# A change to a kernel

A Trainium2 kernel in Tile. Each change is traced through the code before it is run; then its result is given, and at the end why.

## The inputs

From the reference program:

~~~python
kernel_name = 'mk_xattn_ffn_d1_seqx_r2_db2d44'
~~~

The reference program's inputs, by name, type and shape:

~~~text
x: float32 [32, 512, 512]
ctx_1024: float32 [32, 512, 512]
L0_xattn_Wq: float32 [512, 512]
L0_xattn_bq: float32 [512]
L0_xattn_Wk: float32 [512, 512]
L0_xattn_bk: float32 [512]
L0_xattn_Wv: float32 [512, 512]
L0_xattn_bv: float32 [512]
L0_ffn_gate_weight: float32 [8, 512]
L0_ffn_ln_gamma: float32 [512]
L0_ffn_ln_beta: float32 [512]
L0_ffn_wi: float32 [8, 512, 2048]
L0_ffn_wo: float32 [8, 2048, 512]
L0_ffn_conf_w1: float32 [256, 512]
L0_ffn_conf_b1: float32 [256]
L0_ffn_conf_w2: float32 [1, 256]
L0_ffn_conf_b2: float32 [1]
L0_ffn_comp_w: float32 [1, 512]
L0_ffn_comp_b: float32 [1]
~~~

## The kernel

This version passes the check below. Parts that the changes do not touch are left out, as marked.

~~~python
import heapq
from contextlib import ExitStack
import numpy as np
import concourse.bass as bass
import concourse.tile as tile
from concourse import mybir
from concourse._compat import with_exitstack
from concourse.masks import make_identity
F32 = mybir.dt.float32
I32 = mybir.dt.int32
AF = mybir.ActivationFunctionType
ALU = mybir.AluOpType
AX = mybir.AxisListType
P = 128
B, S, D = 32, 512, 512
E, I = 8, 2048
CAP = 1024
TC = S // P
DC = D // P
IC = I // P
EPS = 1e-5
FILTER0 = float(np.exp(4.5j * np.arctan(np.log(1e-10))).real)
UNFILLED = float(1 << 20)
# ... lines 24 to 71 left out
def _bc(ap, shape):
    return ap.to_broadcast(shape)
@with_exitstack
def tile_xattn_ffn(ctx: ExitStack, tc: tile.TileContext, a: dict, gain: float):
# ... lines 76 to 78 left out
    const = ctx.enter_context(tc.tile_pool(name="const", bufs=1))
    dram = ctx.enter_context(tc.tile_pool(name="dram", bufs=1, space=bass.MemoryType.DRAM))
    tokbuf = dram.tile([n_tok, D], F32, name="tokbuf")
    meta = [dram.tile([n_slot, 3], I32, name=f"meta{t}") for t in range(TC)]
    ident = const.tile([P, P], F32, name="ident")
    make_identity(nc, ident)
    gamma = const.tile([P, DC], F32, name="gamma")
    nc.sync.dma_start(gamma, a["gamma"])
    beta = const.tile([P, DC], F32, name="beta")
# ... lines 88 to 90 left out
class Timeline:
    def __init__(self):
        self.heap, self.count = [], 0
    def at(self, t, f, *args):
        heapq.heappush(self.heap, (t, self.count, f, args))
        self.count += 1
    def steps(self, t, dt, gen):
        def step():
            for _ in gen:
                yield dt
        self.at(t, step)
    def run(self):
        while self.heap:
            t, _, f, args = heapq.heappop(self.heap)
            more = f if hasattr(f, "__next__") else f(*args)
            if f is not next and hasattr(more, "__next__"):
                wait = next(more, None)
                if wait is not None:
                    self.at(t + wait, more)
def in_order(tc, first):
    last = {}
    for ins in list(tc.nc.cur_bb.bb.instructions)[first:]:
        prev = last.get(ins.engine)
        if prev is not None:
            tc.add_manual_dep(
                ins, prev,
                mybir.DependencyInfo(mybir.DependencyClass.NoSync, mybir.DependencyReason.DATA),
                reason="planned order",
            )
        last[ins.engine] = ins.name
def rsqrt(nc, pool, x, n, name, most, tag):
    y = pool.tile([P, n], F32, tag=f"rs_y{tag}", bufs=1 + (tag == "n"), name=f"rs_{name}", padded_shape=[P, most])
    bits = pool.tile([P, n], I32, tag=f"rs_i{tag}", bufs=1 + (tag == "n"), name=f"rsi_{name}", padded_shape=[P, most])
# ... lines 124 to 127 left out
    t = pool.tile([P, n], F32, tag=f"rs_t{tag}", bufs=1 + (tag == "n"), name=f"rst_{name}", padded_shape=[P, most])
    for _ in range(3):
# ... lines 130 to 135 left out
def exp(nc, pool, x, n, name, most):
    tile1 = lambda tag, dt: pool.tile([P, n], dt, tag=tag, name=f"{tag}_{name}", padded_shape=[P, most], bufs=1)
# ... lines 138 to 159 left out
def attention_and_routing(tc, a, gain, ident, gamma, beta, tokbuf, meta):
# ... lines 161 to 164 left out
    H = TC // 2
    HS = S // 2
    Q = P // DC
# ... lines 168 to 170 left out
    ROW = 57.5
# ... lines 172 to 174 left out
    with ExitStack() as es:
        pool = lambda name, bufs, **kw: es.enter_context(tc.tile_pool(name=name, bufs=bufs, **kw))
# ... lines 177 to 196 left out
        tt = nc.vector.tensor_tensor
        tok_rows = lambda ap: ap.rearrange("(t p) d -> p t d", p=P)
        rows = lambda ap: ap.rearrange("(c p) n -> p c n", p=P)
        def onward(ap):
            return ap.rearrange("(h w p) d -> w p h d", h=H, p=P)[0]
        def behind(b, ap, h, t, store=False, add=False):
            at_row = bass.IndirectOffsetOnAxis(ap=back[:, b, h : h + 1], axis=0)
            return nc.gpsimd.indirect_dma_start(
                out=ap if store else t,
                out_offset=at_row if store else None,
                in_=t if store else ap,
                in_offset=None if store else at_row,
                bounds_check=n_tok - 1,
                oob_is_err=False,
                **({"compute_op": ALU.add} if add else {}),
            )
        w = [{} for _ in range(B)]
        nmean, vsum, fac, off = (wp.tile([P, B, TC], F32, name=n) for n in ("nmean", "vsum", "fac", "off"))
        wave = wp.tile([P, TC], F32, name="wave")
        fwd = fwdp.tile([P, TC, P], F32, name="fwd")
        fwdq = fwdp.tile([P, 1 + H, 2 * P], F32, name="fwdq")
        inv = wp.tile([P, TC, P], F32, name="inv")
        wt = {n: wtp.tile([P, DC, D], F32, name=f"w{n}") for n in "kvq"}
        bias = wp.tile([P, 3, 2, 2], F32, name="bias")
        signs = wp.tile([P, 4, 1, 2, 2], F32, name="signs")
        plain = {}
        gate = wp.tile([P, DC, Q], F32, name="gate")
        four = wp.tile([P, E], F32, name="four")
        ones = wp.tile([P, P], F32, name="ones")
        tri = [wp.tile([P, P], F32, name=f"tri{way}") for way in range(2)]
        iota8 = wp.tile([P, TC, E], F32, name="iota8")
        iota8m = wp.tile([P, TC, E], F32, name="iota8m")
        entry = wp.tile([P, B, TC, 3], I32, name="entry")
        back = wp.tile([P, B, H], I32, name="back")
        empty = wp.tile([P, E * CAP // P, 3], I32, name="empty")
        before = [None] * (B + 1)
        def load_weight(n):
            p, tag = {"k": (resp, "r"), "v": (resp, "r"), "q": (tokp, "tok")}[n]
            plain[n] = p.tile([P, DC, D], F32, tag=tag, name=f"w{n}_plain")
            nc.sync.dma_start(plain[n], rows(a[f"w{n}"]))
        def turn_weight(n, h, copy):
            copy(
                wt[n][:, :, h * HS : (h + 1) * HS].rearrange("p c (f j) -> p c f j", j=2),
                plain[n].rearrange("p c (j h f) -> p c h f j", j=2, h=2)[:, :, h],
            )
        def offsets():
            plain = nyp.tile([P, 3, 4], F32, tag="nym", name="bias_plain", bufs=1)
            with nc.allow_non_contiguous_dma(reason="one row"):
                for i, n in enumerate("qkv"):
                    nc.scalar.dma_start(plain[:, i], a[f"b{n}"].rearrange("o (g f) -> f (o g)", g=4))
            yield 7.5
            for i, by in enumerate((S * FILTER0, S / gain, S / gain)):
                nc.gpsimd.tensor_scalar(
                    bias[:, i], plain[:, i].rearrange("p (j h) -> p h j", j=2), by, None, ALU.mult
# ... lines 251 to 255 left out
        def small_tables():
# ... lines 257 to 276 left out
            before[0] = sm.tile([P, TC + 1, E], F32, tag="before", name="before_0", bufs=2)
            nc.vector.memset(before[0][:, 0, :], 0.0)
        def load_stats(b):
            p, tag = (tokp, "tokT") if b == 1 else (xsp, "xs")
            w[b]["xs"] = p.tile([P, TC, D], F32, tag=tag, name=f"xs_{b}")
            nc.sync.dma_start(w[b]["xs"], tok_rows(x_in[b]))
        def stats(b, t0, t1):
            def sums(t):
                if t == 0:
                    w[b]["total"] = sm.tile([P, TC], F32, tag="total", name=f"total_{b}")
                x = w[b]["xs"][:, t, :]
                nc.scalar.activation(x, x, AF.Identity, accum_out=w[b]["total"][:, t : t + 1])
            def squares(t):
                x = w[b]["xs"][:, t, :]
                nc.scalar.activation(
                    x, x, AF.Square, bias=nmean[:, b, t : t + 1], accum_out=vsum[:, b, t : t + 1]
                )
# ... lines 294 to 297 left out
        def first_stats(b, t):
            if t == 0:
                w[b]["mx"] = sm.tile([P, TC, 2], F32, tag="mv", name=f"mx_{b}")
            mv = w[b]["mx"]
            st = sm.tile([P, 6], F32, tag="bnst", name=f"bx_{b}_{t}")
            nc.vector.bn_stats(st, w[b]["xs"][:, t, :])
            nc.vector.bn_aggr(mv[:, t, :], st)
            if t == TC - 1:
                nc.vector.tensor_scalar(nmean[:, b, :], mv[:, :, 0], -1.0, None, ALU.mult)
                nc.vector.tensor_scalar(vsum[:, b, :], mv[:, :, 1], float(D), None, ALU.mult)
        def factors(b0, b1):
# ... lines 309 to 311 left out
            tile1 = lambda tag: sm.tile([P, n], F32, tag=tag, name=f"{tag}_{b0}", padded_shape=[P, most], bufs=1)
            v, nm = flat(vsum), flat(nmean)
            arg = sm.tile([P, 2 * n], F32, tag="fa", name=f"fa_{b0}", padded_shape=[P, 2 * most], bufs=1)
# ... lines 315 to 347 left out
        def load_x(b):
            w[b]["x"] = inp.tile([P, TC, D], F32, tag="x", name=f"x_{b}")
            nc.sync.dma_start(w[b]["x"], tok_rows(x_in[b]))
        def load_ctx(b):
            w[b]["ctx"] = c = inp.tile([P, 2, H, D], F32, tag="ctx", name=f"ctx_{b}")
            nc.sync.dma_start(c[:, 0], onward(ctx_in[b]))
            for h in range(H):
                behind(b, flat_rows(ctx_in), h, c[:, 1, h])
        def minus_ctx(b):
            c = w[b]["ctx"][:, 1]
            nc.scalar.activation(c, c, AF.Copy, scale=-1.0)
        def add_ctx(b, i):
            c = w[b]["ctx"]
            nc.gpsimd.dma_start(c[:, i], onward(ctx_in[b]) if i else c[:, 1], accum_op=ALU.add)
        def add_ctx_now(b, i):
            c, to = w[b]["ctx"], w[b]["qs"]
            tt(to[:, i], c[:, 0], c[:, 1], (ALU.add, ALU.subtract)[i])
        def first_fold(j):
            i, k = j % 2, j // 2
            if j == 0:
                w[0]["cs"] = foldp.tile([P, 2, H, D], F32, tag="cs", name="cs_0")
            tt(w[0]["cs"][:, i, k], w[0]["qs"][:, k, 0], w[0]["qs"][:, k, 1], (ALU.add, ALU.subtract)[i])
        def fold_ctx(b, i):
            if i == 0:
                w[b]["cs"] = foldp.tile([P, 2, H, D], F32, tag="cs", name=f"cs_{b}")
            c = w[b]["ctx"]
            tt(w[b]["cs"][:, i], c[:, :, 0], c[:, :, 1], (ALU.add, ALU.subtract)[i])
        def new_qs(b):
            w[b]["qs"] = foldp.tile([P, 2, H, D], F32, tag="qs", name=f"qs_{b}")
        def minus_x(b):
            new_qs(b)
            nc.scalar.activation(w[b]["qs"][:, 1], w[b]["x"][:, H:TC, :], AF.Copy, scale=-1.0)
        def add_x(b, i):
            to = w[b]["x"][:, H:TC, :] if i else w[b]["qs"][:, 1]
            nc.gpsimd.dma_start(to, w[b]["x"][:, 0:H, :], accum_op=ALU.add)
        def add_x_now(b, i):
            if i == 0 and "qs" not in w[b]:
                new_qs(b)
            x = w[b]["x"]
            to = x[:, H:TC, :] if i else w[b]["qs"][:, 1]
            tt(to, x[:, 0:H, :], x[:, H:TC, :], (ALU.subtract, ALU.add)[i])
        def fold_x(b, i):
            x = w[b]["x"]
            tt(w[b]["qs"][:, 0, i, :], x[:, 2, :], x[:, 3, :], (ALU.add, ALU.subtract)[i])
        def signed_x(b, i):
            nc.scalar.activation(w[b]["qs"][:, 0, i, :], w[b]["x"][:, 3, :], AF.Copy, scale=(1.0, -1.0)[i])
        def add_x_quarters(b):
            nc.gpsimd.dma_start(
                w[b]["qs"][:, 0], w[b]["x"][:, 2:3, :].to_broadcast([P, H, D]), accum_op=ALU.add
            )
        def scale(b, t):
            x = w[b]["x"][:, t, :]
            nc.scalar.activation(
                x, x, AF.Identity, bias=off[:, b, t : t + 1], scale=fac[:, b, t : t + 1]
            )
        def forward(b, tag, t, dt):
            def context(ps, dc):
                for i, to in ((0, 0), (2, 3), (1, 1), (3, 2)):
                    nc.tensor.matmul(
                        ps[:, to * P : (to + 1) * P], w[b]["cs"][:, i // 2, i % 2, dc * P : (dc + 1) * P], fwd[:, i, :],
                        start=True, stop=True,
                    )
# ... lines 410 to 422 left out
            def mm(dc):
                if dc == 0:
                    w[b][tag] = fp.tile([P, DC, S], F32, tag=tag, name=f"{tag}_{b}")
                w[b]["ps", tag, dc] = ps = ps_f.tile([P, S], F32, tag="psf", name=f"ps_{tag}_{b}_{dc}")
                (context if tag == "cf" else query)(ps, dc)
# ... lines 428 to 430 left out
        def project(b, n, c, t0, t1, t_blk):
# ... lines 432 to 435 left out
            def mm(ri):
                if ri == 0:
                    w[b][key] = ps_p.tile([P, 2, D], F32, tag="psp", name=f"pp_{n}_{b}_{c}")
                for dc in range(DC):
                    lo = (c * 2 + ri) * P
                    nc.tensor.matmul(
                        w[b][key][:, ri, :], w[b][f][:, dc, lo : lo + P], wt[n][:, dc, :],
                        start=(dc == 0), stop=(dc == DC - 1),
                    )
            def real_rows():
                w[b]["ny", n] = nyp.tile([1, 2, D], F32, tag="ny", name=f"ny_{n}_{b}", bufs=1)
                nc.scalar.copy(w[b]["ny", n], w[b][key][0:1])
            def real_rows_out():
                if "nyid" not in w[b]:
                    w[b]["nyid"] = dr.tile([3, 2 * D], F32, tag="nyid", name=f"nyid_{b}")
                nc.sync.dma_start(w[b]["nyid"][i : i + 1], w[b]["ny", n].rearrange("o l d -> o (l d)"))
            def halves():
                w[b]["xz", n, c] = xzp.tile([P, 2, HS], F32, tag="xz", name=f"xz_{n}_{b}_{c}")
                nc.scalar.copy(w[b]["xz", n, c][:, ::-1, :], w[b][key][:, :, HS:])
            def block(part, op):
                if ("blk", c) not in w[b]:
                    w[b]["blk", c] = blkp.tile(
                        [P, 3, 4, 2 * P], F32, tag=f"blk{c}", name=f"blk{c}_{b}"
                    )
                tt(blk()[:, part], w[b][key][:, :, 0:HS], w[b]["xz", n, c], op)
# ... lines 461 to 469 left out
        def real_lanes(b, t, t_mul, t_out):
            def back_in():
                w[b]["nyi"] = nyp.tile([P, 3, 2, 2, 2], F32, tag="nyi", name=f"nyi_{b}", bufs=1)
                with nc.allow_non_contiguous_dma(reason="two rows"):
                    nc.sync.dma_start(
                        w[b]["nyi"].rearrange("p n l h j -> p (n l) h j"),
                        w[b]["nyid"].rearrange("n (l h f j) -> f (n l) h j", l=2, h=2, j=2),
                    )
            def times(l, r, to, name):
                m = nyp.tile([P, 4, 2, 2, 2], F32, tag="nymm", name=f"nym_{name}_{b}", bufs=1)
# ... lines 480 to 492 left out
            def multiply():
                lane = w[b]["nyi"]
                nc.gpsimd.tensor_tensor(lane[:, :, 0], lane[:, :, 0], bias, ALU.add)
                yield
                yield from times(lane[:, 0], lane[:, 1], lane[:, 0], "qk")
                w[b]["nyo"] = o = nyp.tile([P, 2, 2, 2], F32, tag="nyo", name=f"nyo_{b}", bufs=1)
                yield from times(lane[:, 0], lane[:, 2], o.rearrange("p l j h -> p l h j"), "v")
            def out_again():
                w[b]["nyod"] = dr.tile([P, 8], F32, tag="nyod", name=f"nyod_{b}")
                nc.sync.dma_start(w[b]["nyod"], w[b]["nyo"].rearrange("p l j h -> p (l j h)"))
            def back():
                with nc.allow_non_contiguous_dma(reason="two rows"):
                    marks["row", b] = nc.sync.dma_start(
                        w[b]["y"][0:1, 0].rearrange("o r (g f) -> o (r g) f", f=P),
                        w[b]["nyod"].rearrange("f x -> x f").unsqueeze(0),
                    )
# ... lines 509 to 512 left out
        def matrix_product(b, c, second):
# ... lines 514 to 519 left out
            ab = [
                prodp.tile([P, 2, 2, 4 * n], F32, tag=tag, name=f"{tag}_{name}")
# ... lines 522 to 546 left out
            w[b]["o", c] = o = blkp.tile([P, 4, 2 * n], F32, tag="prod", name=f"o_{name}", bufs=2)
# ... lines 548 to 553 left out
        def components(b, c):
            if c == 0:
                w[b]["y"] = yp.tile([P, 2, 2, D], F32, tag="y", name=f"y_{b}")
            o5 = w[b]["o", c].rearrange("p (r q) (f j) -> p r q j f", r=2, j=2)
            y5 = w[b]["y"][:, c].rearrange("p r (j h f) -> p r j h f", j=2, h=2)
            tt(y5[:, :, :, 0, :], o5[:, :, 0], o5[:, :, 1], ALU.add)
            yield
            tt(y5[:, 0, :, 1, :], o5[:, 1, 0], o5[:, 1, 1], ALU.subtract)
            tt(y5[:, 1, :, 1, :], o5[:, 0, 1], o5[:, 0, 0], ALU.subtract)
            yield
        def inverse(b, c):
            for ri in range(2):
                w[b]["ps", c, ri] = ps = ps_f.tile([P, D], F32, tag="psf", name=f"back_{b}_{c}_{ri}")
                nc.tensor.matmul(ps, inv[:, 2 * c + ri, :], w[b]["y"][:, c, ri, :], start=True, stop=True)
        def sines(b, c):
            if c == 0:
                w[b]["r"] = resp.tile([P, TC, D], F32, tag="r", name=f"r_{b}")
            w[b]["si", c] = si = w[b]["r"][:, 2, :] if c == 0 else w[b]["y"][:, 1, 0, :]
            nc.scalar.copy(si, w[b]["ps", c, 1])
        def part(b, c, i):
            co, si = w[b]["ps", c, 0], w[b]["si", c]
            if c == 0:
                tt(w[b]["r"][:, i, :], co, si, (ALU.add, ALU.subtract)[i])
            else:
                w[b]["odd"] = w[b]["y"][:, 0]
                tt(w[b]["odd"][:, i, :], *((si, co) if i else (co, si)), (ALU.add, ALU.subtract)[i])
        def upper(b):
            tt(w[b]["r"][:, H:TC, :], w[b]["r"][:, 0:H, :], w[b]["odd"], ALU.subtract)
        def lower(b, now=False):
            r = w[b]["r"][:, 0:H, :]
            if now:
                tt(r, r, w[b]["odd"], ALU.add)
            else:
                nc.gpsimd.dma_start(r, w[b]["odd"], accum_op=ALU.add)
        def add_input(b, way):
            r = w[b]["r"]
            if way:
                for h in range(H):
                    behind(b, flat_rows(x_in), h, r[:, 2 * h + 1], add=True)
            else:
                nc.gpsimd.dma_start(r[:, 0::2, :], onward(x_in[b]), accum_op=ALU.add)
        def sums(b):
            if "sum" not in w[b]:
                w[b]["sum"] = sm.tile([P, TC], F32, tag="sum", name=f"sum_{b}")
            return w[b]["sum"]
        def sum_up(b, t):
            r = w[b]["r"][:, t, :]
            nc.scalar.activation(r, r, AF.Identity, accum_out=sums(b)[:, t : t + 1])
        def add_odd(b, t):
            r = w[b]["r"][:, t, :]
            nc.vector.scalar_tensor_tensor(
                r, r, 1.0, w[b]["odd"][:, t % 2, :], ALU.mult, (ALU.add, ALU.subtract)[t // 2],
                accum_out=sums(b)[:, t : t + 1],
            )
        def means(b):
            w[b]["ng"] = sm.tile([P, TC], F32, tag="ng", name=f"ng_{b}")
            nc.scalar.activation(w[b]["ng"], w[b]["sum"], AF.Copy, scale=-1.0 / D)
        def square(b, t):
            if "sq" not in w[b]:
                w[b]["sq"] = sm.tile([P, TC], F32, tag="sq", name=f"sq_{b}")
            if t == 0 and b < B - 1:
                w[b]["tok"] = tokp.tile([P, TC, D], F32, tag="tok", name=f"tok_{b}")
            elif t == 0:
                w[b]["room"] = prodp.tile([P, TC, D], F32, tag="pa", name="room")
            nc.scalar.activation(
                w[b]["tok" if b < B - 1 else "room"][:, t, :], w[b]["r"][:, t, :], AF.Square,
                bias=w[b]["ng"][:, t : t + 1], accum_out=w[b]["sq"][:, t : t + 1],
            )
        def residual(b, t0, t1, t_in):
            for c, t in enumerate((t0, t1)):
                at(t, inverse, b, c)
                at(t + 1.85, sines, b, c)
                at(t + 2.5 + 1.6 * c, part, b, c, 0)
                at(t + 3.1 + 1.6 * c, part, b, c, 1)
            at(t1 + 5.3, upper, b)
            at(t1 + 6.2, lower, b)
            for way in range(2):
                at(t_in + 0.5 * way, add_input, b, way)
        def residual_last(b, t0, t1):
            def twice():
                r = w[b]["r"]
                nc.scalar.copy(r[:, H:TC, :], r[:, 0:H, :])
            for c, t in enumerate((t0, t1)):
                at(t, inverse, b, c)
                at(t + 1.85, sines, b, c)
# ... lines 639 to 646 left out
        def norms(b):
            arg = sm.tile([P, 2, TC], F32, tag="na", name=f"na_{b}")
# ... lines 649 to 656 left out
            w[b]["nm"] = nm = sm.tile([P, 2, TC], F32, tag="nb", name=f"nb_{b}")
            marks["norms"] = tt(nm, r, _bc(w[b]["ng"].unsqueeze(1), [P, 2, TC]), ALU.mult)
            yield
            w[b]["one"] = one = sm.tile([P, TC], F32, tag="n1", name=f"n1_{b}")
            nc.vector.tensor_scalar(one, r[:, 0, :], 1.0, None, ALU.add)
            yield
        def token(b, t):
            if "tok" not in w[b]:
                w[b]["tok"] = tokp.tile([P, TC, D], F32, tag="tok", name=f"tok_{b}")
            nc.scalar.activation(
                w[b]["tok"][:, t, :], w[b]["r"][:, t, :], AF.Identity,
                bias=w[b]["nm"][:, 1, t : t + 1], scale=w[b]["rs"][:, t : t + 1],
            )
        def result(b, t):
            r = w[b]["r"][:, t, :]
            nc.scalar.activation(
                r, r, AF.Identity, bias=w[b]["nm"][:, 0, t : t + 1], scale=w[b]["one"][:, t : t + 1]
            )
        def store_tokens(b):
            marks["tok", b] = nc.sync.dma_start(tok_rows(tokbuf[b * S : (b + 1) * S, :]), w[b]["tok"])
        def store_on(b):
            nc.sync.dma_start(onward(a["out"][b * S : (b + 1) * S, :]), w[b]["r"][:, 0::2, :])
        def store_behind(b, h):
            marks["r", b] = behind(b, a["out"], h, w[b]["r"][:, 2 * h + 1], store=True)
        def transposes(b, dc, ts, psum=None):
            if "tokT" not in w[b]:
                w[b]["tokT"] = tokp.tile([P, DC, S], F32, tag="tokT", name=f"tokT_{b}")
            if ("pt", dc) not in w[b]:
                w[b]["pt", dc] = psum() if psum else ps_t.tile([P, S], F32, tag="pst", name=f"pt_{b}_{dc}")
            for t in ts:
                nc.tensor.transpose(
                    w[b]["pt", dc][:, t * P : (t + 1) * P], w[b]["tok"][:, t, dc * P : (dc + 1) * P], ident
                )
        def turned(b, dc, vector=False):
            to, ps = w[b]["tokT"][:, dc, :], w[b]["pt", dc]
            g, o = gamma[:, dc : dc + 1], beta[:, dc : dc + 1]
            if vector:
                nc.vector.tensor_scalar(to, ps, g, o, ALU.mult, ALU.add)
            else:
                nc.scalar.activation(to, ps, AF.Identity, bias=o, scale=g)
        def logits(b):
            w[b]["lp"] = ps_t.tile([P, S], F32, tag="pst", name=f"lp_{b}")
            for dc in range(DC):
                nc.tensor.matmul(
                    w[b]["lp"][dc * Q : (dc + 1) * Q, :], gate[:, dc, :], w[b]["tokT"][:, dc, :],
                    start=True, stop=True,
                )
        def shares(b):
            w[b]["lps"] = w[b]["tokT"][:, 0, :]
            nc.scalar.copy(w[b]["lps"], w[b]["lp"])
        def add_shares(b):
            w[b]["lg"] = ps_s.tile([P, TC, E], F32, tag="pss", name=f"lg_{b}")
            for t in range(TC):
                nc.tensor.matmul(
                    w[b]["lg"][:, t, :], w[b]["lps"][:, t * P : (t + 1) * P], four, start=True, stop=True
                )
        def choose(b):
            shape = [P, TC, E]
            tile8 = lambda n: sm.tile(shape, F32, tag=n, name=f"{n}_{b}")
            tile1 = lambda n: sm.tile([P, TC], F32, tag=n, name=f"{n}_{b}")
# ... lines 717 to 741 left out
        def ranks(b):
            w[b]["rk"] = rk = ps_s.tile([P, TC, E], F32, tag="pss", name=f"rk_{b}")
            for way in range(2):
                to = rk[:, way::2, :]
                nc.tensor.matmul(to, tri[way], w[b]["hot"][:, way::2, :], start=True, stop=False)
                nc.tensor.matmul(to, ones, before[b][:, way:TC:2, :], start=False, stop=True)
        def weigh(b):
            w[b]["ex"] = ex = sm.tile([P, TC, E], F32, tag="ex", name=f"ex_{b}")
            nc.scalar.activation(ex, w[b]["d"], AF.Exp)
        def place(b):
            den = sm.tile([P, TC], F32, tag="den", name=f"den_{b}")
# ... lines 753 to 759 left out
            rank = sm.tile([P, TC], F32, tag="rank", name=f"rank_{b}")
# ... lines 761 to 766 left out
            w[b]["slot"] = slot = sm.tile([P, TC], I32, tag="slot", name=f"slot_{b}")
            marks["slot"] = tt(slot, top, rank, ALU.add)
            yield
        def count(b):
            if b + 1 < B:
                before[b + 1] = sm.tile([P, TC + 1, E], F32, tag="before", name=f"before_{b + 1}", bufs=2)
                nc.vector.tensor_copy(before[b + 1][:, 0, :], before[b][:, TC, :])
        def scatter(b):
            for t in range(TC):
                nc.gpsimd.indirect_dma_start(
                    out=meta[t],
                    out_offset=bass.IndirectOffsetOnAxis(ap=w[b]["slot"][:, t : t + 1], axis=0),
                    in_=entry[:, b, t, :],
                    in_offset=None,
                    bounds_check=E * CAP - 1,
                    oob_is_err=False,
                )
        pair = {}
        def two(dc):
            if dc % 2 == 0:
                pair[dc // 2] = ps_p.tile([P, 2, S], F32, tag="psp", name=f"pt_pair_{dc // 2}")
            return pair[dc // 2][:, dc % 2, :]
# ... lines 789 to 791 left out
        at(-7.8, load_weight, "k")
        at(-7.7, load_stats, 0)
        at(-7.6, load_stats, 1)
        at(-7.5, load_weight, "v")
        at(-7.4, load_x, 0)
        at(-7.3, offsets)
        at(-7.1, lambda: nc.sync.dma_start(wave, a["wave"]))
        at(-7.0, lambda: nc.sync.dma_start(fwdq, a["fwdq"]))
        at(-6.8, load_weight, "q")
        at(-6.6, small_tables)
        at(3.5, load_ctx, 1)
        at(7.5, load_stats, 2)
        at(24.0, lambda: nc.sync.dma_start(inv, a["inv"]))
        at(24.1, lambda: nc.sync.dma_start(gate[:, :, 0:E], rows(a["gate"])))
        at(29.2, load_x, 1)
        for t in range(TC):
            at(36.0 + 0.1 * t, lambda t=t: nc.sync.dma_start(meta[t].rearrange("(p c) w -> p c w", p=P), empty))
        at(-4.7, new_qs, 0)
        for t, f, *args in (
            (-4.6, add_ctx_now, 0, 0), (-3.5, first_fold, 0), (-2.9, first_fold, 1),
            (-2.3, add_ctx_now, 0, 1), (-1.2, first_fold, 2), (-0.6, first_fold, 3),
            (23.4, minus_ctx, 1), (16.0, add_ctx, 1, 0), (25.0, add_ctx, 1, 1),
            (25.6, add_x_now, 0, 0), (26.7, add_x_now, 0, 1), (27.9, fold_x, 0, 0), (28.5, fold_x, 0, 1),
        ):
            at(t, f, *args)
        for h in range(2):
            at(0.2 + h, turn_weight, "k", h, nc.vector.tensor_copy)
            at(4.2 + 1.3 * h, turn_weight, "v", h, nc.scalar.copy)
            at(15.3 + 1.3 * h, turn_weight, "q", h, nc.scalar.copy)
        for t in range(TC):
            at(22.5 + 0.74 * t, scale, 0, t)
        for b in range(2):
            for t in range(TC):
                at(2.2 + 3.0 * b + 0.75 * t, first_stats, b, t)
        ahead = [(0, 12.6, 19.4), (0, 28.0, 41.1), (0, 59.2, 62.2)]
        ahead += [(b, *t) for b in range(1, B) for t in ((20.4, 26.2), (39.2, 46.8))]
        for b, (row, t0, t1) in zip(range(2, B), ahead):
            stats(b, base[row] + t0, base[row] + t1)
            if b + 1 < B:
                at(base[row] + t1 + 3.0, load_stats, b + 1)
        steps(8.3, 0.21, factors(0, 2))
        steps(44.5, 0.45, factors(2, 4))
        steps(base[2] + 2.0, 0.85, factors(4, 7))
        steps(base[4] + 2.0, 1.7, factors(7, 11))
        steps(base[7] + 2.0, 2.6, factors(11, 17))
        steps(base[12] + 2.0, 3.4, factors(17, 27))
        steps(base[17] + 2.0, 6.0, factors(27, B))
        for b in range(B):
            o = base[b]
            last = b == B - 1
            tx, tn, ta, tf, tl, cf, cl, cn, c0, c1 = {
                0: (36.9, 39.9, 40.1, 49.2, 51.0, 34.6, 37.0, 66.0, 45.0, 67.2),
                1: (27.8, 30.9, 32.0, 40.0, 50.0, 27.5, 30.5, 49.2, 40.0, 53.0),
            }.get(b, (13.2, 17.4, 18.7, 31.0, 40.5, 16.3, 19.4, 41.5, 29.0, 44.5))
            if b + 1 < B:
                for t in range(TC):
                    at(o + tx + 0.74 * t, scale, b + 1, t)
                at(o + tn, minus_x, b + 1)
                if b:
                    at(o + tf + 1.3, add_x_quarters, b + 1)
                for i in range(2):
                    at(o + ta + 0.2 * i, add_x, b + 1, i)
                    at(o + tf + 0.6 * i, signed_x if b else fold_x, b + 1, i)
                    at(o + cf + 1.1 * i, fold_ctx, b + 1, i)
            if b + 2 < B:
                at(o + tl, load_x, b + 2)
                at(o + cl, load_ctx, b + 2)
                at(o + cn, minus_ctx, b + 2)
                at(o + c0, add_ctx, b + 2, 0)
                at(o + c1, add_ctx, b + 2, 1)
            forward(b, "cf", o, 0.875)
            if b == 0:
                times = {"k0": (3.7, 7.15, 12.4), "v0": (10.6, 14.05, 19.3), "k1": (17.5, 20.95, 25.0)}
                times |= {"v1": (24.4, 27.85, 33.0), "q0": (36.6, 40.05, 45.5), "q1": (43.5, 46.95, 51.6)}
                forward(0, "qf", 31.3, 1.31)
            else:
                times = {"k0": (8.75, 12.2, 18.6), "q0": (15.65, 19.1, 24.4), "v0": (24.75, 29.9, 34.6)}
                times |= {"k1": (33.8, 37.7, 42.0), "q1": (41.15, 45.05, 49.6), "v1": (49.5, 53.75, 59.0)}
                forward(b, "qf", o + 3.5, 1.31)
            for n, (t0, t1, tb) in times.items():
                project(b, n[0], int(n[1]), o + t0, o + t1, o + tb)
            if b == 0:
                real_lanes(b, o + 49.0, o + 53.0, o + 60.0)
                pt = 29.2, 51.2, 60.2, 38.2, 61.6, 71.0
            else:
                real_lanes(b, o + 38.9, *((o + 39.5, o + 48.3) if last else (o + 45.0, o + 58.5)))
                if last:
                    pt = 30.6, 40.4, 49.2, 53.0, 62.4, 71.2
                else:
                    pt = 30.6, 41.6, 51.0, 54.4, 64.2, 73.6
            steps(o + pt[0], 1.13, matrix_product(b, 0, False))
            steps(o + pt[1], 1.1, matrix_product(b, 0, True))
            steps(o + pt[2], 0.6, components(b, 0))
            steps(o + pt[3], 1.1, matrix_product(b, 1, False))
            steps(o + pt[4], 1.1, matrix_product(b, 1, True))
            steps(o + pt[5], 0.6, components(b, 1))
            o1, o2 = base[b + 1], base[b + 2]
            if not last:
                residual(b, o1 + 22.6, o1 + 28.2, o1 + 41.0)
                for t in range(TC):
                    at(o1 + 61.7 + 1.31 * t, sum_up, b, t)
                    at(o1 + 66.4 + 0.9 * t, square, b, t)
                at(o1 + 66.35, means, b)
            if b < B - 2:
                for t in range(TC):
                    at(o2 + 26.2 + 0.74 * t, token, b, t)
                    at(o2 + 36.4 + 0.74 * t, result, b, t)
                steps(o2 + 12.5, 0.42, norms(b))
                at(o2 + 30.0, store_tokens, b)
                if b < B - 3:
                    at(o2 + 40.2, store_behind, b, 0)
                    at(o2 + 52.0, store_behind, b, 1)
                    at(o2 + 65.0, store_on, b)
                else:
                    at(o2 + 42.9, store_on, b)
                    at(o2 + 44.5, store_behind, b, 0)
                    at(o2 + 51.0, store_behind, b, 1)
                for dc, (t0, t1) in enumerate(((33.35, 35.5), (37.25, 38.3), (44.6, 45.2), (52.95, 53.6))):
                    at(o2 + t0, transposes, b, dc, range(TC))
                    at(o2 + t1, turned, b, dc)
                lp, sh, lg, ch, cd, ct, rk, we, pl, sc = (
                    (66.25, 70.05, 73.15, 74.0, 0.5, 83.0, 85.65, 89.0, 90.0, 104.5)
                    if b < B - 3
                    else (62.0, 62.9, 63.6, 64.0, 0.25, 67.5, 67.6, 67.2, 68.2, 70.5)
                )
                at(o2 + lp, logits, b)
                at(o2 + sh, shares, b)
                at(o2 + lg, add_shares, b)
                steps(o2 + ch, cd, choose(b))
                at(o2 + ct, count, b)
                at(o2 + rk, ranks, b)
                at(o2 + we, weigh, b)
                steps(o2 + pl, cd, place(b))
                at(o2 + sc, scatter, b)
            elif b == B - 2:
                for t in range(TC):
                    at(end + 15.2 + 0.72 * t, token, b, t)
                    at(end + 25.4 + 0.7 * t, result, b, t)
                steps(end + 12.5, 0.17, norms(b))
                at(end + 17.9, store_tokens, b)
                at(end + 28.3, store_on, b)
                for h in range(H):
                    at(end + 28.3 + (0.1, 1.7)[h], store_behind, b, h)
                for dc in range(DC):
                    other = lambda dc=dc: ps_p.tile([P, 2, S], F32, tag="psp", name=f"pt_{B - 2}_{dc}")[:, 0, :]
                    at(end + 18.0 + 0.9 * dc, transposes, b, dc, range(TC), other if dc % 2 else None)
                    at(end + 18.6 + 0.9 * dc, turned, b, dc)
                at(end + 22.1, logits, b)
                at(end + 22.5, shares, b)
                at(end + 23.2, add_shares, b)
                steps(end + 23.6, 0.17, choose(b))
                at(end + 25.6, ranks, b)
                at(end + 25.7, count, b)
                at(end + 25.3, weigh, b)
                steps(end + 26.0, 0.2, place(b))
                at(end + 27.8, scatter, b)
            else:
                residual_last(b, o + 57.15, end + 15.6)
                for t in range(TC):
                    at(end + 22.3 + 0.72 * t, square, b, t)
                steps(end + 25.1, 0.19, norms(b))
                for t in range(TC):
                    at(end + 28.2 + 0.72 * t, token, b, t)
                    at(end + 40.7 + 0.72 * t, result, b, t)
                    for dc in range(DC):
                        at(end + 31.5 + 0.72 * t, transposes, b, dc, (t,), lambda dc=dc: two(dc))
                at(end + 31.1, store_tokens, b)
                at(end + 43.6, store_on, b)
                for h in range(H):
                    at(end + 43.6 + (0.1, 1.7)[h], store_behind, b, h)
                for dc in range(DC):
                    at(end + 34.5 + 0.7 * (dc // 2), turned, b, dc, dc % 2 == 1)
                at(end + 36.0, logits, b)
                at(end + 37.1, shares, b)
                at(end + 37.8, add_shares, b)
                steps(end + 38.2, 0.22, choose(b))
                at(end + 40.6, ranks, b)
                at(end + 39.7, weigh, b)
                steps(end + 41.6, 0.22, place(b))
                at(end + 43.3, scatter, b)
        plan.run()
        in_order(tc, first)
        return marks
P1, P2, P3, P4, P5, P6, P7 = (0, 0), (1, 2), (6, 3), (3, 6), (4, 4), (5, 5), (2, 1)
def sums_a(nc, s):
    tt = nc.vector.tensor_tensor
    tt(s(4), s(2), s(3), ALU.add)
    tt(s(5), s(4), s(0), ALU.subtract)
    tt(s(6), s(1), s(5), ALU.subtract)
    return tt(s(2), s(0), s(2), ALU.subtract)
def sums_b(nc, s, b12=None):
    tt = nc.vector.tensor_tensor
    b12 = s(1) if b12 is None else b12
    tt(s(4), b12, s(0), ALU.subtract)
    tt(s(5), s(3), s(4), ALU.subtract)
    tt(s(6), s(2), s(5), ALU.subtract)
    tt(s(1), s(3), b12, ALU.subtract)
class Blocks:
    def __init__(self, nc, room, a, b):
        self.nc = nc
        self.a = [a(0, 0), a(0, 1), a(1, 0), a(1, 1)] + [room[:, i] for i in range(3)]
        self.b = [b(0, 0), room[:, 6], b(1, 0), b(1, 1)] + [room[:, i] for i in range(3, 6)]
        sums_a(nc, lambda s: self.a[s])
        sums_b(nc, lambda s: self.b[s], b(0, 1))
    def product(self, psum, temp, name):
        nc, tt = self.nc, self.nc.vector.tensor_tensor
        banks = [psum.tile([P, 4, P], F32, tag="r", name=f"s{i}_{name}") for i in range(2)]
        out = temp.tile([P, 4, P], F32, tag="q", name=f"q_{name}", bufs=1)
        for (x, y), bank, at in (
            (P1, 0, 0), (P2, 0, 1), (P6, 0, 2), (P5, 1, 0), (P7, 1, 1), (P3, 1, 2), (P4, 1, 3)
        ):
            for i in range(4):
                nc.tensor.matmul(
                    banks[bank][:, at], self.a[x][:, i], self.b[y][:, i], start=(i == 0), stop=(i == 3)
                )
        one, two = banks
        both = [P, 2, P]
        nc.scalar.copy(out[:, 2], one[:, 0])
        tt(out[:, 0::3], one[:, 1:3], _bc(out[:, 2:3], both), ALU.add)
        tt(out[:, 1:3], two[:, 0:2], _bc(out[:, 3:4], both), ALU.add)
        tt(out[:, 3], two[:, 0], out[:, 2], ALU.add)
        tt(out[:, 1:3], two[:, 2:4], out[:, 1:3], ALU.add)
        return out.rearrange("p (m d) n -> p m (d n)", m=2)
def block_product(
    nc, psum, temp, name, lhs, rhs, k, out=(None,) * 4, then=(None,) * 4, deep={}, ahead={}
):
    tt = nc.vector.tensor_tensor
    def product(n, which):
        if n in ahead:
            ahead[n]()
        if n in deep:
            return deep[n]()
        to = psum.tile([P, 2, 256], F32, tag="r", name=f"r{n}_{name}")
        a, b = which
        for m in range(2):
            for i in range(k):
                nc.tensor.matmul(to[:, m, :], lhs(a, m, i), rhs(b, i), start=(i == 0), stop=(i == k - 1))
        return to
    tile = lambda tag, **kw: temp.tile([P, 2, 256], F32, tag=tag, name=f"{tag}_{name}", **kw)
    c = list(out)
    def result(i, place, x, y):
        c[i] = place if c[i] is None else c[i]
        tt(c[i], x, y, ALU.add)
        if then[i] is not None:
            then[i]()
    p1, u2, u3 = tile("p1"), tile("u2"), tile("u3", bufs=1)
    nc.scalar.copy(p1, product(1, P1))
    p2 = product(2, P2)
    tt(u2, product(6, P6), p1, ALU.add)
    result(0, p1, p2, p1)
    tt(u3, product(7, P7), u2, ALU.add)
    p5 = product(5, P5)
    tt(u2, p5, u2, ALU.add)
    result(3, tile("u4", bufs=1) if c[3] is None else None, p5, u3)
    result(2, u3, product(4, P4), u3)
    result(1, u2, product(3, P3), u2)
    return c
def experts(tc, a, ident, gamma, beta, tokbuf, meta, marks):
    nc = tc.nc
    after = lambda i: tc.issue_after(getattr(i, "ins", i))
    n_tok = B * S
    SC = CAP // P
    H = min(512, CAP)
    HC = H // P
    G = 4
    N = 256
    with ExitStack() as es:
        pool = lambda name, bufs, **kw: es.enter_context(tc.tile_pool(name=name, bufs=bufs, **kw))
        wip = pool("wip", 1)
        wop = pool("wop", 1)
        hp = pool("hp", 1)
        gp = pool("gp", 5)
        tmp = pool("tmp", 2)
        tp = pool("tp", 1)
        mp = pool("mp", 1)
        ps_r = pool("ps_r", 6, space=bass.MemoryType.PSUM)
        ps_x = pool("ps_x", 2, space=bass.MemoryType.PSUM)
        def load_wi(e, g):
            t = wip.tile([P, 7, 2, N], F32, tag=f"wi{g}", name=f"wi_{e}_{g}")
            for h in range(2):
                cut = a["wi"][e][:, (h * G + g) * N : (h * G + g + 1) * N]
                nc.sync.dma_start(
                    t[:, 2 * h : 2 * h + 2].rearrange("p s k i -> p (s k) i"),
                    cut.rearrange("(c p) i -> p c i", p=P),
                )
            return t
        def sum_wi(t):
            sums_a(nc, lambda s: t[:, s])
            return t
        def load_wo(e):
            t = [wop.tile([P, 2 * G, N], F32, tag=f"wo{s}", name=f"wo_{e}_{s}") for s in range(7)]
            for s in range(4):
                i, d = divmod(s, 2)
                cut = a["wo"][e][i * I // 2 : (i + 1) * I // 2, d * N : (d + 1) * N]
                nc.sync.dma_start(t[s], cut.rearrange("(k p) d -> p k d", p=P))
            return t
        def sum_wo(t):
            for h in range(2):
                sums_b(nc, lambda s: t[s][:, h * G : (h + 1) * G])
            return t
        with after(marks["row", B - 2]):
            wi = [load_wi(0, g) for g in range(G - 1)]
        with after(marks["row", B - 1]):
            wi.append(load_wi(0, G - 1))
            wo = load_wo(0)
        for g, t in enumerate(wi):
            with after(marks["norms" if g < 2 else "slot"]):
                sum_wi(t)
        ms = tp.tile([P, 14 * N], I32, tag="xt", name="ms")[:, 0 : TC * E * SC * 3]
        ms = ms.rearrange("p (t s w) -> p t s w", t=TC, w=3)
        for t in range(TC):
            nc.sync.dma_start(
                ms[:, t].rearrange("p (e c) w -> p e c w", c=SC),
                meta[t].rearrange("(e p c) w -> p e c w", p=P, c=SC),
            )
        both = gp.tile([P, 2, E * SC, 3], I32, tag="g", name="both", padded_shape=[P, 2, E * SC, 4])
        ids = mp.tile([P, 2, E, SC], I32, name="ids")
        wgt = mp.tile([P, E, SC], F32, name="wgt")
        for to, words, view, op in (
            (ids.rearrange("p w e c -> p (e c) w"), slice(0, 2), lambda t: t, ALU.min),
            (wgt.rearrange("p e c -> p (e c)").unsqueeze(2), slice(2, 3), lambda t: t.bitcast(F32), ALU.max),
        ):
            src, mid = view(ms)[:, :, :, words], view(both)[:, :, :, words]
            nc.vector.tensor_tensor(mid, src[:, 0:2], src[:, 2:4], op)
            nc.vector.tensor_tensor(to, mid[:, 0], mid[:, 1], op)
        tid, gid = ids[:, 0], ids[:, 1]
        nc.vector.tensor_scalar(gid, gid, float(n_tok - 1), None, ALU.min)
        def gather(e, half):
            toks = []
            for c in range(half * HC, (half + 1) * HC):
                t = gp.tile([P, D], F32, tag="g", name=f"g_{e}_{c}")
                nc.gpsimd.indirect_dma_start(
                    out=t,
                    out_offset=None,
                    in_=tokbuf,
                    in_offset=bass.IndirectOffsetOnAxis(ap=gid[:, e, c : c + 1], axis=0),
                    bounds_check=n_tok - 1,
                    oob_is_err=False,
                )
                toks.append(t)
            return toks
        def turn(e, half, toks):
            t = tp.tile([P, 7, 2, N], F32, tag="xt", name=f"xt_{e}_{half}")
            for dc in range(DC):
                pt = ps_x.tile([P, H], F32, tag="psx", name=f"ept_{e}_{half}_{dc}")
                for j in range(HC):
                    nc.tensor.transpose(
                        pt[:, j * P : (j + 1) * P], toks[j][:, dc * P : (dc + 1) * P], ident
                    )
                h, k = divmod(dc, 2)
                nc.scalar.activation(
                    t[:, 2 * h : 2 * h + 2, k, :], pt.rearrange("p (s n) -> p s n", s=2), AF.Identity,
                    bias=beta[:, dc : dc + 1], scale=gamma[:, dc : dc + 1],
                )
            sums_b(nc, lambda s: t[:, s])
            return t
        def finish(e, half, c):
            for s in range(HC):
                h, m = divmod(s, 2)
                col = half * HC + s
                o = gp.tile([P, D], F32, tag="g", name=f"o_{e}_{col}")
                for d in range(2):
                    nc.scalar.activation(
                        o[:, d * N : (d + 1) * N], c[2 * h + d][:, m, :], AF.Copy, scale=wgt[:, e, col : col + 1]
                    )
                nc.gpsimd.indirect_dma_start(
                    out=a["out"],
                    out_offset=bass.IndirectOffsetOnAxis(ap=tid[:, e, col : col + 1], axis=0),
                    in_=o,
                    in_offset=None,
                    bounds_check=n_tok - 1,
                    oob_is_err=False,
                    compute_op=ALU.add,
                )
        xt = turn(0, 0, gather(0, 0))
        hid = hp.tile([P, G, 7, 2, N], F32, name="hid")
        for e in range(E):
            for half in range(CAP // H):
                last = half == CAP // H - 1
                nxt = (e, half + 1) if not last else (e + 1, 0) if e + 1 < E else None
                for g in range(G):
                    h = hid[:, g]
                    out = [h[:, s] for s in (0, 2, 1, 3)]
                    block_product(
                        nc, ps_r, tmp, f"{e}_{half}_{g}",
                        lambda s, m, k: wi[g][:, s, k, m * P : (m + 1) * P],
                        lambda s, k: xt[:, s, k, :], 2, out,
                        [lambda o=o: nc.scalar.activation(o, o, AF.Gelu) for o in out],
                    )
                    done = sums_a(nc, lambda s: h[:, s])
                    if e == half == 0 and g == 1:
                        with after(done):
                            sum_wo(wo)
                if last and e + 1 < E:
                    wi = [sum_wi(load_wi(e + 1, g)) for g in range(G)]
                toks = gather(*nxt) if nxt is not None else None
                sub = {}
                def halve(n, a, b):
                    room = tp.tile([P, 7, 4, P], F32, tag="xt", name=f"sums_{e}_{half}_{n}")
                    right = wo[b].rearrange("p (g q) (d n) -> p q g d n", q=2, d=2)
                    sub[n] = Blocks(
                        nc, room, lambda m, q: hid[:, :, a, q, m * P : (m + 1) * P],
                        lambda q, d: right[:, q, :, d, :],
                    )
                def turn_next():
                    nonlocal xt
                    if nxt is not None:
                        xt = turn(*nxt, toks)
                c = block_product(
                    nc, ps_r, tmp, f"{e}_{half}_o",
                    lambda s, m, k: hid[:, k // 2, s, k % 2, m * P : (m + 1) * P],
                    lambda s, k: wo[s][:, k, :], 2 * G,
                    deep={n: lambda n=n: sub[n].product(ps_r, tmp, f"{e}_{half}_{n}") for n in (2, 7, 4)},
                    ahead={
                        1: lambda: halve(2, *P2), 6: lambda: halve(7, *P7), 5: lambda: halve(4, *P4),
                        3: turn_next,
                    },
                )
                if last and e + 1 < E:
                    wo = sum_wo(load_wo(e + 1))
                finish(e, half, c)
def _build(inputs):
    import concourse.bacc as bacc
    table, gain = _constants()
    g = lambda name: np.ascontiguousarray(inputs[name])
    t = lambda name: np.ascontiguousarray(np.asarray(inputs[name]).T)
    arrays = {
        "x": g("x"),
        "ctx": g("ctx_1024"),
        "wq": t("L0_xattn_Wq"),
        "wk": t("L0_xattn_Wk"),
        "wv": t("L0_xattn_Wv"),
        "bq": g("L0_xattn_bq").reshape(1, D),
        "bk": g("L0_xattn_bk").reshape(1, D),
        "bv": g("L0_xattn_bv").reshape(1, D),
        "gate": t("L0_ffn_gate_weight"),
        "gamma": np.ascontiguousarray(g("L0_ffn_ln_gamma").reshape(DC, P).T),
        "beta": np.ascontiguousarray(g("L0_ffn_ln_beta").reshape(DC, P).T),
        "wi": g("L0_ffn_wi"),
        "wo": g("L0_ffn_wo"),
        **table,
    }
    nc = bacc.Bacc("TRN2", target_bir_lowering=False, num_devices=1)
    args = {
        n: nc.dram_tensor(f"in_{n}", v.shape, mybir.dt.from_np(v.dtype), kind="ExternalInput").ap()
        for n, v in arrays.items()
    }
    args["out"] = nc.dram_tensor("out_0", (B * S, D), F32, kind="ExternalOutput").ap()
    with tile.TileContext(nc) as tc:
        tile_xattn_ffn(tc, args, gain)
    return nc, {f"in_{n}": v for n, v in arrays.items()}
def kernel(**inputs):
    from concourse.bass_utils import run_bass_kernel_spmd as run
    nc, arrays = _build(inputs)
    r = run(nc, [arrays], core_ids=[0])
    return r.results[0]["out_0"].reshape(B, S, D)
~~~

## The check

Each version is built for the chip and then run in the instruction-level simulator with its race detector on. The run must end, and the outputs must be finite and agree with the reference within bounds. A version can fail by a data race, a semaphore race, a deadlock, NaN or inf, wrong values, a read of memory that it has not written, or a refusal by the build. The simulator fills memory that was never written with NaN and refuses most reads of bytes that still belong to an earlier tile. Tile gives a tile its slot at its first write; tiles of one tag take their slots in the order in which the code first writes them, while other ready work may be reordered; a deadlock over slots is found when the kernel is built.

## Change 1, to the kernel above

~~~diff
--- before.py
+++ after.py
@@ -989,8 +989,8 @@
 class Blocks:
     def __init__(self, nc, room, a, b):
         self.nc = nc
-        self.a = [a(0, 0), a(0, 1), a(1, 0), a(1, 1)] + [room[:, i] for i in range(3)]
-        self.b = [b(0, 0), room[:, 6], b(1, 0), b(1, 1)] + [room[:, i] for i in range(3, 6)]
+        self.a = [a(0, 0), a(0, 1), a(1, 0), a(1, 1)] + room[0:3]
+        self.b = [b(0, 0), room[6], b(1, 0), b(1, 1)] + room[3:6]
         sums_a(nc, lambda s: self.a[s])
         sums_b(nc, lambda s: self.b[s], b(0, 1))
     def product(self, psum, temp, name):
@@ -1184,15 +1184,26 @@
                             sum_wo(wo)
                 if last and e + 1 < E:
                     wi = [sum_wi(load_wi(e + 1, g)) for g in range(G)]
-                toks = gather(*nxt) if nxt is not None else None
-                sub = {}
+                toks, sub = [], {}
+                small = [
+                    pl.tile([P, 4, P], F32, tag=tag, name=f"small{i}_{e}_{half}")
+                    for i, (pl, tag) in enumerate([(gp, "g")] * 5 + [(tmp, "p1"), (tmp, "u2")])
+                ]
                 def halve(n, a, b):
-                    room = tp.tile([P, 7, 4, P], F32, tag="xt", name=f"sums_{e}_{half}_{n}")
+                    if n == 6:
+                        room = small
+                    else:
+                        room = tp.tile([P, 7, 4, P], F32, tag="xt", name=f"sums_{e}_{half}_{n}")
+                        room = [room[:, i] for i in range(7)]
                     right = wo[b].rearrange("p (g q) (d n) -> p q g d n", q=2, d=2)
                     sub[n] = Blocks(
                         nc, room, lambda m, q: hid[:, :, a, q, m * P : (m + 1) * P],
                         lambda q, d: right[:, q, :, d, :],
                     )
+                def behind_seventh():
+                    halve(4, *P4)
+                    if nxt is not None:
+                        toks.extend(gather(*nxt))
                 def turn_next():
                     nonlocal xt
                     if nxt is not None:
@@ -1201,10 +1212,10 @@
                     nc, ps_r, tmp, f"{e}_{half}_o",
                     lambda s, m, k: hid[:, k // 2, s, k % 2, m * P : (m + 1) * P],
                     lambda s, k: wo[s][:, k, :], 2 * G,
-                    deep={n: lambda n=n: sub[n].product(ps_r, tmp, f"{e}_{half}_{n}") for n in (2, 7, 4)},
+                    deep={n: lambda n=n: sub[n].product(ps_r, tmp, f"{e}_{half}_{n}") for n in (2, 6, 7, 4)},
                     ahead={
-                        1: lambda: halve(2, *P2), 6: lambda: halve(7, *P7), 5: lambda: halve(4, *P4),
-                        3: turn_next,
+                        1: lambda: halve(2, *P2), 2: lambda: halve(6, *P6), 6: lambda: halve(7, *P7),
+                        5: behind_seventh, 3: turn_next,
                     },
                 )
                 if last and e + 1 < E:
~~~

### Trace

1. The diff, hunk by hunk.
 - `Blocks.__init__`: `room` becomes an indexable list. `self.a` takes `room[0:3]`, `self.b` takes `room[6]` and `room[3:6]`.
 - Main loop of `experts`: `toks` starts as an empty list. `small` declares seven [P, 4, P] F32 tiles: five on `gp` tag "g", one on `tmp` tag "p1", one on `tmp` tag "u2".
 - `halve`: for `n == 6` it uses `small`; otherwise a "xt" tile of `tp` cut into seven views.
 - `behind_seventh`: new; runs `halve(4, *P4)` and then the gathers for the next half.
 - `deep` gains 6, so product 6 goes through `Blocks.product` (two "r" banks of PSUM and the "q" tile) instead of one "r" tile.
 - `ahead` gains `2: halve(6, *P6)`, and entry 5 becomes `behind_seventh`.

2. `Blocks` indexing. Before, `room[:, i] for i in range(3)`, `room[:, 6]` and `range(3, 6)`. Now the list gives the same seven pieces in the same places. For n = 2, 7 and 4 each piece is a [P, 4, P] view, as before; for 6 each piece is a whole [P, 4, P] tile, and `self.a[x][:, i]` gives [P, P]. List plus list is legal Python. All pieces are SBUF, fp32, fit for VectorE and for a matmul operand. Nothing changes for the old three.

3. Does halving product 6 destroy something another product reads? `sums_a` ends with `tt(s(2), s(0), s(2), ALU.subtract)`, and s(2) is `a(1, 0)`, that is `hid[:, :, 5, 0, P:2P]`. The left indices in P1..P7 are 0, 1, 6, 3, 4, 5, 2, all different, so slot 5 of `hid` is read by product 6 alone. `sums_b` gets `b12 = b(0, 1)` and writes s(1), which is `room[6]`, plus s(4) to s(6), which are `room[3:6]`. `wo[5]` is untouched. Closed.

4. Who writes `small` before it is read? `product(2, P2)` calls `ahead[2]`, hence `halve(6, ...)`, whose `sums_a` and `sums_b` write all seven pieces. The last readers are the matmuls of `sub[6].product`, called from `product(6, P6)` later. `hid[:, g, 5]` was written by `sums_a(nc, lambda s: h[:, s])` and `wo[5]` by `sum_wo`. No unwritten read.

5. Slots of "g": five slots of 2048 bytes; a [P, 4, P] F32 tile is 4 × 128 × 4 = 2048 bytes, so the size does not grow. First-write order in one half: five `small` tiles at `ahead[2]`, four gathered tiles at `ahead[5]`, four `o` tiles in `finish`. The `small` tiles are last read by the matmuls of product 6, which the code places before product 5. Had the gathers stayed in front of `block_product`, four of five slots would be held until `turn_next`; they were moved, so the tag itself has no loop in it.

6. Slots of "p1" and "u2", two each. Within this call `p1` is written by `nc.scalar.copy(p1, product(1, P1))`, then `small[5]` takes the other slot. `small[6]` takes a "u2" slot before this call's `u2` does. The preceding half's `c` lives in p1, u2, u3 and u4 tiles until its `finish`, which is earlier in the code and needs nothing from here. Those tags allow it.

7. `toks` reaches `turn_next`: the order in `block_product` is products 1, 2, 6, 7, 5, 4, 3. The gathers run at 5, the turn at 3, so four tiles are in `toks` by then. With `nxt` None both do nothing.

8. The "q" tag: `out = temp.tile([P, 4, P], F32, tag="q", name=f"q_{name}", bufs=1)`. One slot serves every deep product. The order of first writes and last reads in the passing code: q_2 written by `p2 = product(2, P2)`, read last by `result(0, p1, p2, p1)`; q_7 written after that and read by `tt(u3, product(7, P7), u2, ALU.add)`; q_4 written after that. One q tile was live at a time.

9. With 6 in `deep`, is q_2 still live when q_6 needs the slot? The lines are:
 `p2 = product(2, P2)`
 `tt(u2, product(6, P6), p1, ALU.add)`
 `result(0, p1, p2, p1)`
 Product 6 now first writes q_6 by `nc.scalar.copy(out[:, 2], one[:, 0])`. That write needs the sole "q" slot, which q_2 holds until its last reader, `tt(c[0], x, y, ALU.add)` inside `result(0, ...)` with x = p2.

10. Could the scheduler move `result(0, ...)` ahead of product 6 and so free the slot? In the output call `out` is left at `(None,) * 4`, so `c[0] = place = p1`, and that instruction writes `p1`. The line before it, `tt(u2, product(6, P6), p1, ALU.add)`, reads `p1`. Tile tracks write-after-read, so `result(0)` must follow the u2 addition. The u2 addition reads q_6, so it must follow q_6's writes. Chain: q_6's copy waits for q_2's release; the release waits for `result(0)`; `result(0)` waits for the u2 addition on p1; the u2 addition waits for q_6. The cycle is closed, with no schedule that escapes it.

11. Does it apply to the first trip, e = 0, half = 0? The four `block_product` calls for g use no `deep`, so they never touch "q". The output call of that trip is the first with q_2 and q_6, and it already holds the cycle. A middle trip (e = 4, half 1) and the last (e = 7, half 1) are the same; `nxt` has no part in it.

12. Remaining places. PSUM "r" has six buffers of one 2 KiB bank each; product 6 now asks for two instead of one, and its readers (the scalar copy and vector additions) follow inside `product`; they are held only by the q slot. `tt(u2, ...)` reading SBUF q and SBUF p1 is a legal VectorE operand pair; the Trainium skill limits a VectorE instruction to at most one tensor input from PSUM, and here there is none. "xt" rooms for 2, 7, 4 and the next `xt` keep their order. None of the partly omitted functions lies on the path.

13. Weighing. Steps 2 to 7 and 12 give no fault. Steps 9 and 10 give one that holds on every schedule: two live "q" tiles with `bufs=1`, the first of which cannot be let go before the second is read. It is met while slots are assigned, before any value is computed. The forecast is a deadlock over slots, found when the kernel is built.

Verdict before the run: it deadlocks (chance of passing: 3 in 100).

### Result

The version deadlocked.

~~~text
DeadlockException: Deadlock detected!
Tile wi_1_0_14702 (needed by I-14703, InstDMACopy from kernel.py::1073) is waiting for a slot of tag 'wi0' of pool 'wip' (bufs=1); all of that tag's slots are held by wi_0_0_13846.
Tile wi_1_1_14709 (needed by I-14710, InstDMACopy from kernel.py::1073) is waiting for a slot of tag 'wi1' of pool 'wip' (bufs=1); all of that tag's slots are held by wi_0_1_13849.
Tile wi_1_2_14716 (needed by I-14717, InstDMACopy from kernel.py::1073) is waiting for a slot of tag 'wi2' of pool 'wip' (bufs=1); all of that tag's slots are held by wi_0_2_13852.
Tile wi_1_3_14723 (needed by I-14724, InstDMACopy from kernel.py::1073) is waiting for a slot of tag 'wi3' of pool 'wip' (bufs=1); all of that tag's slots are held by wi_0_3_13855.
Tile wo_1_0_15024 (needed by I-15031, InstDMACopy from kernel.py::1086) is waiting for a slot of tag 'wo0' of pool 'wop' (bufs=1); all of that tag's slots are held by wo_0_0_13858.
Tile wo_1_1_15025 (needed by I-15032, InstDMACopy from kernel.py::1086) is waiting for a slot of tag 'wo1' of pool 'wop' (bufs=1); all of that tag's slots are held by wo_0_1_13859.
Tile wo_1_2_15026 (needed by I-15033, InstDMACopy from kernel.py::1086) is waiting for a slot of tag 'wo2' of pool 'wop' (bufs=1); all of that tag's slots are held by wo_0_2_13860.
Tile wo_1_3_15027 (needed by I-15034, InstDMACopy from kernel.py::1086) is waiting for a slot of tag 'wo3' of pool 'wop' (bufs=1); all of that tag's slots are held by wo_0_3_13861.
Tile q_0_0_6_14260 (needed by I-14289, InstTensorCopy from kernel.py::1009) is waiting for a slot of tag 'q' of pool 'tmp' (bufs=1); all of that tag's slots are held by q_0_0_2_14215.
Tile s1_0_0_4_14379 (needed by I-14393, InstMatmult from kernel.py::1004) is waiting for a slot of tag 'r' of pool 'ps_r' (bufs=6); all of that tag's slots are held by r5_0_0_o_14358, s0_0_0_4_14378, s0_0_0_6_14258, s0_0_0_7_14296, s1_0_0_6_14259, s1_0_0_7_14297.
[cut]
~~~

## Trying a fix

Steps 9 and 10 found it: `q_0_0_6_14260`, needed by the copy I-14289, waits on tag 'q' (bufs=1), held by `q_0_0_2_14215`. Its release sits behind the u2 addition through p1. The wi, wo and 'r' lines printed before the cut follow from it. Result 0 needs an earlier read and a place other than p1.

~~~diff
--- before.py
+++ after.py
@@ -1038,10 +1038,10 @@
     nc.scalar.copy(p1, product(1, P1))
     p2 = product(2, P2)
+    result(0, tile("u4", bufs=1) if c[0] is None else None, p2, p1)
     tt(u2, product(6, P6), p1, ALU.add)
-    result(0, p1, p2, p1)
     tt(u3, product(7, P7), u2, ALU.add)
     p5 = product(5, P5)
     tt(u2, p5, u2, ALU.add)
-    result(3, tile("u4", bufs=1) if c[3] is None else None, p5, u3)
+    result(3, p1, p5, u3)
     result(2, u3, product(4, P4), u3)
     result(1, u2, product(3, P3), u2)
~~~

Result 0 now reads q_2 and writes the u4 tile without touching p1, so 'q' frees before q_6. p1 then takes result 3, after its last readers. The count of tiles stays; a second 2048-byte q slot would crowd a nearly full SBUF. The u4 slot is wanted earlier, but the preceding `finish` frees it. The remaining risk is a hidden loop over 'g', 'p1' or 'r'; recounting their orders shows none. Chance of passing: 87 in 100.

The patched version passed the check.

The run confirms that the slot loop is gone and that the values hold in the simulator; the patched version was not run on a chip. The patch cures the fault and keeps the whole change. Result 0 now needs the sole "u4" slot before product 6, so the preceding half's `finish` must have released it by then. The two edits, to result 0 and to result 3, were tested only together.

## Why change 1 failed

The rule is that Tile gives a slot at a tile's first write and frees it after the tile's last access, and keeps a write behind earlier reads of the same bytes. The check's text gives the first part; the rest is how Tile tracks tiles. With `bufs=1`, the last reader of one tile may then not wait for anything computed from the next.

In the passing kernel product 6 returned an "r" tile in PSUM, so no second "q" tile was wanted before q_2's release.

On a chip. The build stops while the instructions are being ordered, so no program exists and nothing reaches a chip.

The trace in hindsight. The forecast was right. Steps 9 and 10 decided it, and the loop appeared in expert 0, half 0, as step 11 said. The result leaves steps 5 and 6 untested in the failing version, but the patched version keeps the "g", "p1" and "u2" use of `small` and passed, although `p1` now receives result 3 in place of result 0. Neither forecast rested on left-out lines, and the passing run shows no second fault.

To carry over. When a further product is routed through a helper whose output has a `bufs=1` tag, list for each earlier tile of that tag its last reader, and check whether that reader must wait, for example by overwriting an operand, for something computed from the new tile.
